# A change to a kernel

A Trainium2 kernel in Tile for eight cores. Each change is traced through the code before it is run; then its result is given, and at the end why.

## The inputs

From the reference program:

~~~python
kernel_name = 'mk_audio_tower_d1_tok_audfeat768_r4_4eade9'
~~~

The reference program's inputs, by name, type and shape, before any split over the cores:

~~~text
x: bfloat16 [128, 125, 192]
L0_tok_gamma: bfloat16 [192]
L0_tok_beta: bfloat16 [192]
L0_tok_w: bfloat16 [192]
L0_tok_b: bfloat16 [1]
L0_attn_w_qkv: bfloat16 [192, 2304]
L0_attn_w_out: bfloat16 [768, 192]
L0_attn_b_out: bfloat16 [192]
L0_ffn_shared_gate: bfloat16 [192, 384]
L0_ffn_shared_up: bfloat16 [192, 384]
L0_ffn_shared_down: bfloat16 [384, 192]
L0_ffn_routed_gate: bfloat16 [3, 192, 384]
L0_ffn_routed_up: bfloat16 [3, 192, 384]
L0_ffn_routed_down: bfloat16 [3, 384, 192]
L0_ffn_router_w: bfloat16 [192, 3]
L0_ffn_routing_bias: bfloat16 [3]
~~~

## The kernel

This version passes the check below. Parts that the changes do not touch are left out, as marked.

~~~python
import numpy as np
import ml_dtypes
from contextlib import ExitStack
import concourse.bass as bass
import concourse.tile as tile
from concourse import mybir
BF = mybir.dt.bfloat16
F32 = mybir.dt.float32
I32 = mybir.dt.int32
ACT = mybir.ActivationFunctionType
ALU = mybir.AluOpType
AX = mybir.AxisListType
ET = mybir.EngineType
NB, NT, KP, D = 16, 125, 87, 192
H, DH, E, I = 12, 64, 3, 384
HP = H // 2
INNER = H * DH
BS = [4, 4, 4, 4]
NG = len(BS)
OB = [sum(BS[:g]) for g in range(NG)]
MB = max(BS)
PM = 116
def gt(g):
    return BS[g] * KP
def nch(g):
    return -(-gt(g) // PM)
def cn(g):
    return -(-gt(g) // nch(g))
def c0(g, c):
    return min(c * cn(g), gt(g) - cn(g))
EPS = 1e-5
BIG = 1e26
TAB = "exp_and_others"
TAB0 = "natural_log_exp_and_others"
def input_shard_spec():
    return {"x": (("core_a", "core_b", "hbm"), None, None)}
def kernel(tc, ins, outs):
    nc = tc.nc
# ... lines 39 to 46 left out
    with ExitStack() as es:
        cp = es.enter_context(tc.sbuf_pool(name="const", bufs=1))
        wk = es.enter_context(tc.sbuf_pool(name="work", bufs=2))
        pp = es.enter_context(tc.psum_pool(name="ps", bufs=8))
        es.enter_context(tc.manual_schedule(engines={ET.PE, ET.Activation, ET.DVE, ET.Pool}))
        TT = nc.vector.tensor_tensor
        STT = nc.vector.scalar_tensor_tensor
        TS = nc.vector.tensor_scalar
        MM = nc.tensor.matmul
        def ps(dtype=F32):
            return pp.tile([128, 512 if dtype == F32 else 1024], dtype, name="bank", tag="bank")
        dma = nc.sync.dma_start
        cb = cp.tile([128, 128 + KP], BF, name="cb")
        tri = cp.tile([128, NT], F32, name="tri")
        x_sb = cp.tile([128, NB, D], BF, name="x_sb")
        gb = cp.tile([128, 3, D], BF, name="gb")
        b0 = cp.tile([128, 1], BF, name="b0")
        xv = x[:, :, :].rearrange("b n d -> n b d")
        def load_x(g):
            dma(out=x_sb[:NT, OB[g]:OB[g] + BS[g], :], in_=xv[:, OB[g]:OB[g] + BS[g], :])
        hb = BS[0] // 2
        dma(out=x_sb[:NT, 0:hb, :], in_=xv[:, 0:hb, :])
        dma(out=x_sb[:NT, hb:BS[0], :], in_=xv[:, hb:BS[0], :])
        dma(out=gb[:, 0, :], in_=ins["L0_tok_gamma"][:].partition_broadcast(128))
        dma(out=gb[:, 1, :], in_=ins["L0_tok_w"][:].partition_broadcast(128))
        dma(out=cb[:, :], in_=cb_d[:, :])
        dma(out=tri[:, :], in_=tri_d[:, :])
        dma(out=gb[:, 2, :], in_=ins["L0_tok_beta"][:].partition_broadcast(128))
        dma(out=b0[:, :], in_=ins["L0_tok_b"][:].partition_broadcast(128))
        load_x(1)
        wqkv = cp.tile([128, 2, 3 * INNER], BF, name="wqkv")
        dma(out=wqkv[:, 0, :], in_=ins["L0_attn_w_qkv"][0:128, :])
        dma(out=wqkv[64:128, 1, :], in_=ins["L0_attn_w_qkv"][128:192, :])
# ... lines 80 to 82 left out
        iota = cb[:, 128:128 + KP]
        dma(out=x_sb[NT:NT + 1, :, :], in_=ins["L0_attn_b_out"][:].partition_broadcast(NB).unsqueeze(0))
        wo = cp.tile([128, HP, D], BF, name="wo")
        dma(out=wo[:, :, :], in_=ins["L0_attn_w_out"][:, :].rearrange("(a p) d -> p a d", p=128))
        rw = cp.tile([128, 3, E], BF, name="rw")
        rwd = ins["L0_ffn_router_w"]
        dma(out=rw[:, 0, :], in_=rwd[0:128, :])
        dma(out=rw[0:64, 1, :], in_=rwd[128:192, :])
        dma(out=rw[64:128, 1, :], in_=rwd[0:64, :])
        dma(out=rw[:, 2, :], in_=rwd[64:192, :])
        rb = cp.tile([128, E], BF, name="rb")
        dma(out=rb[:, :], in_=ins["L0_ffn_routing_bias"][:].partition_broadcast(128))
        wgu = cp.tile([128, 2, 2, 4, I], BF, name="wgu")
        for j, nm in enumerate(("gate", "up")):
            s = ins["L0_ffn_shared_" + nm]
            r = ins["L0_ffn_routed_" + nm]
            dma(out=wgu[:, 0, j, 0, :], in_=s[0:128, :])
            dma(out=wgu[0:64, 1, j, 0, :], in_=s[128:192, :])
            dma(out=wgu[:, 0, j, 1:4, :], in_=r[:, 0:128, :].rearrange("e k i -> k e i"))
            dma(out=wgu[0:64, 1, j, 1:4, :], in_=r[:, 128:192, :].rearrange("e k i -> k e i"))
        wd = cp.tile([128, 4, 3, D], BF, name="wd")
        dma(out=wd[:, 0, :, :], in_=ins["L0_ffn_shared_down"][:, :].rearrange("(a p) d -> p a d", p=128))
        dma(out=wd[:, 1:4, :, :].rearrange("p e a d -> p (e a) d"),
            in_=ins["L0_ffn_routed_down"][:, :, :].rearrange("e (a p) d -> p (e a) d", p=128))
        ones = cp.tile([128, 1], BF, name="ones")
        P = cp.tile([128, NB, 2 * PM + KP], BF, name="P")
        V1 = [cp.tile([128, MB, H, DH + 1], BF, name=f"V{i}") for i in range(2)]
        zz = cp.tile([128, NB, H], F32, name="zz")
        am = cp.tile([128, 4], F32, name="am")
        fl = cp.tile([128, 1], F32, name="fl")
        epst = cp.tile([128, 1], F32, name="epst")
        nc.gpsimd.memset(epst[:, :], EPS)
        mhalf = cp.tile([128, MB], F32, name="mhalf")
        nmr = cp.tile([128, NB], F32, name="nmr")
        nc.gpsimd.memset(mhalf[:, :], -0.5)
        nc.gpsimd.memset(P[96:128, 0:BS[0], PM:PM + KP], 1.0)
        nc.vector.memset(wqkv[0:64, 1, :], 0.0)
        nc.vector.memset(V1[0][:, :, :, DH:], 1.0)
        warm = cp.tile([128, 512], BF, name="warm")
        nc.vector.memset(warm[:, :], 0.0)
        nc.gpsimd.memset(P[96:128, OB[1]:OB[2], PM:PM + KP], 1.0)
        nc.gpsimd.memset(V1[1][:, :, :, DH:], 1.0)
        nc.gpsimd.memset(ones[:, :], 1.0)
        nc.gpsimd.memset(fl[:, :], 0.0)
        nc.gpsimd.memset(P[:, 0:OB[1], PM + KP:], 0.0)
        nc.gpsimd.memset(P[96:128, OB[2]:, PM:PM + KP], 1.0)
        last = range(OB[NG - 1], NB)
        P3 = cp.tile([128, 3, 7 * KP], BF, name="P3")
        def fills():
            nc.gpsimd.memset(P[:, :, 0:PM], 0.0)
            nc.gpsimd.memset(P[:, OB[1]:, PM + KP:], 0.0)
            nc.gpsimd.memset(P3[:, :, 0:3 * KP], 0.0)
            nc.gpsimd.memset(P3[:, :, 4 * KP:], 0.0)
            nc.gpsimd.memset(P3[96:128, :, 3 * KP:4 * KP], 1.0)
            nc.gpsimd.memset(wgu[64:128, 1, :, :, :].bitcast(F32), 0.0)
        nc.scalar.preload_act_table_set(TAB0)
        gw = cp.tile([128, D], F32, name="gw")
        junk = cp.tile([128, 2, D], F32, name="junk")
        bw = cp.tile([128, D], F32, name="bw")
        gj = cp.tile([128, D], F32, name="gj")
        gsum = cp.tile([128, 1], F32, name="gsum")
        bsum = cp.tile([128, 1], F32, name="bsum")
        csum = cp.tile([128, 1], F32, name="csum")
        xn = cp.tile([128, NB, D], BF, name="xn")
        rank = cp.tile([128, NB], F32, name="rank")
        sc = cp.tile([128, NB], F32, name="sc")
        rstd = cp.tile([128, NB], F32, name="rstd")
        mv = cp.tile([128, NB, 2], F32, name="mv")
        G = [dict() for _ in range(NG)]
        MC = max(nch(g) for g in range(NG))
# ... lines 153 to 156 left out
        due = {}
        def defer(d, f):
            due.setdefault(ticks[0] + d, []).append(f)
        def run(fs):
            for f in fs:
                ticks[0] += 1
                for q in due.pop(ticks[0], []):
                    q()
                f()
        def chain(fs, first=1, per=1):
            for i, f in enumerate(fs):
                defer(first + i // per, f)
        def flush():
            while due:
                ticks[0] += 1
                for q in due.pop(ticks[0], []):
                    q()
        def sel_a(g, per=1):
# ... lines 175 to 178 left out
            dot = wk.tile([128, MB], F32, name="dot")
            st = wk.tile([128, MB, 6], F32, name="st")
            t = wk.tile([128, 6, MB], F32, name="tsm")
            ib = wk.tile([128, MB], I32, name="ib")
            s3 = wk.tile([128, 3, MB], BF, name="s3")
# ... lines 184 to 186 left out
            def bn(i):
                nc.vector.bn_stats(out=st[:n, i, :], in_=x_sb[:n, bs[i], :])
            def ag(i):
                nc.vector.bn_aggr(out=mv[:n, bs[i], :], in_=st[:n, i, :])
# ... lines 191 to 196 left out
            def sq():
                TT(out=y2, in0=y, in1=y, op=ALU.mult)
            def vy():
                STT(out=a, in0=var, scalar=EPS, in1=y2, op0=ALU.add, op1=ALU.mult)
            def wf():
                TS(out=a, in0=a, scalar1=-0.5, scalar2=1.5, op0=ALU.mult, op1=ALU.add)
            def yw():
                TT(out=y, in0=y, in1=a, op=ALU.mult)
# ... lines 205 to 244 left out
            B = lambda i: (lambda: bn(i))
            A = lambda i: (lambda: ag(i))
            T = lambda i: (lambda: dt(i))
# ... lines 248 to 262 left out
        def sel_b(g):
            bs = range(OB[g], OB[g] + BS[g])
            n = NT
            s3 = G[g]["s3"]
            if g == 0:
                sr = [ps() for _ in bs]
                row = lambda i: sr[i][:n, 0:n]
            else:
                sr = [ps() for _ in range(-(-BS[g] // 4))]
                row = lambda i: sr[i // 4][:n, (i % 4) * n:(i % 4 + 1) * n]
            for i, b in enumerate(bs):
                for k in range(3):
                    MM(row(i), lhsT=s3[:n, k, i:i + 1].to_broadcast([n, n]), rhs=ident[:n, :n], start=(k == 0), stop=(k == 2))
            jk = wk.tile([128, 2, NT], BF, name="jk")
            def rk(b, i):
                STT(out=jk[:n, i % 2], in0=row(i), scalar=sc[:n, b:b + 1], in1=tri[:n],
                    op0=ALU.subtract, op1=ALU.is_gt, accum_out=rank[:n, b:b + 1])
            def oh(b):
                TS(out=P[:n, b, PM:PM + KP], in0=iota[:n], scalar1=rank[:n, b:b + 1], scalar2=None, op0=ALU.is_equal)
                if g == NG - 1 and b - OB[g] < 3:
                    nc.gpsimd.tensor_copy(out=P3[:n, b - OB[g], 3 * KP:4 * KP], in_=P[:n, b, PM:PM + KP])
            for i, b in enumerate(bs):
                rk(b, i)
                if i > 0:
                    oh(b - 1)
            oh(bs[-1])
        def sel_c(g):
            n = NT
            T = gt(g)
            G[g]["xnT"] = xnT = wk.tile([128, 2, MB * KP], BF, name="xnT")
            for k in range(2):
                gx = ps()
                for i in range(BS[g]):
                    b = OB[g] + i
                    MM(gx[:, i * KP:(i + 1) * KP], lhsT=xn[:n, b, k * 64:k * 64 + 128], rhs=P[:n, b, PM:PM + KP],
                       start=True, stop=True)
                if k == 0 or g > 0:
                    nc.scalar.copy(out=xnT[:, k, 0:T], in_=gx[:, 0:T])
                else:
                    nc.vector.tensor_copy(out=xnT[:, k, 0:T], in_=gx[:, 0:T])
        def alloc_qkv(g):
            G[g]["qT"] = wk.tile([128, HP, MB * KP], BF, name="qT")
            G[g]["kT"] = wk.tile([128, HP, MB * KP], BF, name="kT")
            G[g]["oT"] = wk.tile([128, HP, MB * KP], BF, name="oT", bufs=3)
        def qk_unit(g, p):
            xnT = G[g]["xnT"]
            T = gt(g)
# ... lines 310 to 331 left out
        def at_r(g, u, mx=False):
            qT, kT = G[g]["qT"], G[g]["kT"]
            b, hf = divmod(u, 2)
            bs = slice(b * KP, (b + 1) * KP)
            w = 3 * KP
            def scores(T, a, bb, start):
                for j in range(3):
                    for par in range(2):
                        r = slice(par * 64, par * 64 + 64)
                        MM(T[par][:KP, j * KP:(j + 1) * KP], lhsT=a[r, hf * 3 + j, bs], rhs=bb[r, hf * 3 + j, bs],
                           start=start, stop=True, skip_group_check=not start)
            if mx:
                S = [ps(), ps()]
                scores(S, qT, kT, True)
                nm = wk.tile([128, 2, 3], BF, name="nm", bufs=1)
                for par in range(2):
                    nc.vector.tensor_reduce(out=nm[:KP, par], in_=S[par][:KP, 0:w].rearrange("p (j m) -> p j m", j=3),
                                            axis=AX.X, op=ALU.max, negate=True)
            T = [ps(), ps()]
            if mx:
                for par in range(2):
                    for j in range(3):
                        MM(T[par][:KP, j * KP:(j + 1) * KP], lhsT=nm[:KP, par, j:j + 1].to_broadcast([KP, KP]),
                           rhs=ident[:KP, :KP], start=(j == 0), stop=False, skip_group_check=True)
            scores(T, kT, qT, not mx)
            at = wk.tile([128, 2, w], BF, name="at", bufs=4)
            for par in range(2):
                nc.scalar.activation(out=at[:KP, par, :], in_=T[par][:KP, 0:w], func=ACT.Exp, scale=DH ** -0.5)
            G[g]["at", u] = at
        def at_c(g, u):
            at = G[g]["at", u]
            b, hf = divmod(u, 2)
            O = ps()
            for j in range(3):
                for par in range(2):
                    i = 2 * j + par
                    MM(O[:KP, i * (DH + 1):(i + 1) * (DH + 1)], lhsT=at[:KP, par, j * KP:(j + 1) * KP],
                       rhs=V1[g % 2][:KP, b, hf * 6 + i, :], start=True, stop=True)
            if hf == 0:
                G[g]["o", b] = wk.tile([128, H, DH], BF, name="o", bufs=3)
            Ov = O[:KP, 0:6 * (DH + 1)].rearrange("p (h d) -> p h d", h=6)
            hs = slice(hf * 6, hf * 6 + 6)
            z = zz[:KP, OB[g] + b, hs]
            nc.vector.reciprocal(out=z, in_=Ov[:, :, DH])
            ob = G[g]["o", b]
            defer(1, lambda: TT(out=ob[:KP, hs, :], in0=Ov[:, :, 0:DH], in1=z.unsqueeze(2).to_broadcast([KP, 6, DH]), op=ALU.mult))
        def at_x(g, b):
            o = G[g]["o", b]
            tp = ps(BF)
            for p in range(HP):
                nc.tensor.transpose(tp[:, p * 88:p * 88 + KP], in_=o[:KP, 2 * p:2 * p + 2, :].rearrange("p h d -> p (h d)"),
                                    identity=ident[:KP, :KP])
            nc.scalar.copy(out=G[g]["oT"][:, :, b * KP:(b + 1) * KP], in_=tp[:, 0:HP * 88].rearrange("p (a n) -> p a n", a=HP)[:, :, 0:KP])
        def alloc_ffn(g):
            G[g]["h"] = wk.tile([128, MC, D], F32, name="h", bufs=3)
            G[g]["hn"] = wk.tile([128, MC, 2 * D], BF, name="hn")
            G[g]["hnT"] = wk.tile([128, 3, MB * KP], BF, name="hnT")
            G[g]["lp"] = None
        def wout(g, c):
            n = cn(g)
            hp = ps()
            hs = hp[:n, 0:D]
            if g == NG - 1 and c < 2:
                bl = list(range((2 * n - 1) // KP + 1))
                pl = lambda b: P3[:NT + 1, b, 3 * KP - b * KP + c:3 * KP - b * KP + c + 2 * (n - 1) + 1:2]
                ol = lambda p: G[g]["oT"][:, p, c:c + 2 * (n - 1) + 1:2]
            else:
                t0 = c0(g, c)
                bl = list(range(t0 // KP, (t0 + n - 1) // KP + 1))
                pl = lambda b: P[:NT + 1, OB[g] + b, PM + t0 - b * KP:PM + t0 - b * KP + n]
                ol = lambda p: G[g]["oT"][:, p, t0:t0 + n]
            for i, b in enumerate(bl):
                MM(hs, lhsT=pl(b), rhs=x_sb[:NT + 1, OB[g] + b, :], start=(i == 0), stop=False)
            for p in range(HP):
                MM(hs, lhsT=ol(p), rhs=wo[:, p, :], start=False, stop=(p == HP - 1))
            st = wk.tile([128, 6], F32, name="st2")
            nc.vector.bn_stats(out=st[:n, :], in_=hs)
            nc.scalar.copy(out=G[g]["h"][:n, c, :], in_=hs)
            m2 = wk.tile([128, 4], F32, name="m2", bufs=4)
            def stat():
                nc.vector.bn_aggr(out=m2[:n, 0:2], in_=st[:n, :])
                rsqrt(m2[:n, 2:3], m2[:n, 1:2], m2[:n, 3:4])
                if g == NG - 1:
                    nc.gpsimd.tensor_scalar(out=m2[:n, 3:4], in0=m2[:n, 0:1], scalar1=m2[:n, 2:3], scalar2=-1.0,
                                            op0=ALU.mult, op1=ALU.mult)
            G[g]["m2", c] = m2
            if g == NG - 1:
                stat()
                chain([lambda: None, lambda: None, lambda: ln_a(g, c), lambda: ln_b(g, c)])
            else:
                chain([stat, lambda: None, lambda: None, lambda: ln_a(g, c), lambda: ln_b(g, c)])
        def ln_a(g, c):
            n = cn(g)
            h, m2 = G[g]["h"], G[g]["m2", c]
            hf = wk.tile([128, D], F32, name="hf", bufs=3)
# ... lines 427 to 432 left out
        def ln_b(g, c):
            n = cn(g)
            hn, hf = G[g]["hn"], G[g]["hf", c]
            (nc.vector if g == NG - 1 else nc.gpsimd).tensor_tensor(out=hn[:n, c, D:], in0=hf[:n], in1=hn[:n, c, 0:D], op=ALU.subtract)
        def tr(g, c):
            n = cn(g)
            hn, hnT = G[g]["hn"], G[g]["hnT"]
            tp = ps(BF)
            for k in range(3):
                nc.tensor.transpose(tp[:, k * PM:k * PM + n], in_=hn[:n, c, k * 128:(k + 1) * 128], identity=ident[:n, :n])
            nc.scalar.copy(out=hnT[:, :, c0(g, c):c0(g, c) + n], in_=tp[:, 0:3 * PM].rearrange("p (k n) -> p k n", k=3)[:, :, 0:n])
        def router(g):
            n = cn(g)
            NCH = nch(g)
            hnT = G[g]["hnT"]
            lp = ps()
            for c in range(NCH):
                for k in range(3):
                    MM(lp[:n, c * E:(c + 1) * E], lhsT=hnT[:, k, c0(g, c):c0(g, c) + n], rhs=rw[:, k, :],
                       start=(k == 0), stop=(k == 2))
            r = wk.tile([128, 4, MC, E], F32, name="r")[:, :, 0:NCH, :]
            m = wk.tile([128, 2, MC, 1], F32, name="m")[:, :, 0:NCH, :]
            TT(out=r[:n, 0], in0=lp[:n, 0:NCH * E].rearrange("p (c e) -> p c e", c=NCH),
               in1=rb[:n].unsqueeze(1).to_broadcast([n, NCH, E]), op=ALU.add)
            nc.scalar.activation(out=r[:n, 1], in_=r[:n, 0], func=ACT.Exp, scale=-1.0)
            G[g]["cw"] = cw = wk.tile([128, MC, E], F32, name="cw")[:, 0:NCH, :]
            kp = r[:n, 2]
            chain([
                lambda: TS(out=r[:n, 1], in0=r[:n, 1], scalar1=1.0, scalar2=None, op0=ALU.add),
                lambda: nc.vector.reciprocal(out=r[:n, 0], in_=r[:n, 1]),
                lambda: nc.vector.tensor_reduce(out=m[:n, 0], in_=r[:n, 0], axis=AX.X, op=ALU.min),
                lambda: TT(out=r[:n, 1], in0=r[:n, 0], in1=m[:n, 0].to_broadcast([n, NCH, E]), op=ALU.not_equal),
                lambda: TT(out=m[:n, 1], in0=r[:n, 1, :, 1:2], in1=r[:n, 1, :, 2:3], op=ALU.mult),
                lambda: (TS(out=kp[:, :, 0:1], in0=m[:n, 1], scalar1=-1.0, scalar2=1.0, op0=ALU.mult, op1=ALU.add),
                         STT(out=kp[:, :, 1:2], in0=m[:n, 1], scalar=1.0, in1=r[:n, 1, :, 2:3], op0=ALU.add, op1=ALU.subtract),
                         nc.vector.tensor_copy(out=kp[:, :, 2:3], in_=r[:n, 1, :, 2:3])),
                lambda: TT(out=r[:n, 1], in0=kp, in1=r[:n, 0], op=ALU.mult),
                lambda: nc.vector.tensor_reduce(out=m[:n, 0], in_=r[:n, 1], axis=AX.X, op=ALU.add),
                lambda: nc.vector.reciprocal(out=m[:n, 1], in_=m[:n, 0]),
                lambda: TS(out=r[:n, 3], in0=r[:n, 1], scalar1=0.5, scalar2=None, op0=ALU.mult),
                lambda: TT(out=cw[:n], in0=r[:n, 3], in1=m[:n, 1].to_broadcast([n, NCH, E]), op=ALU.mult)], per=2 if g == NG - 1 else 1)
        def gu_units(g):
            G[g]["hT"] = hT = wk.tile([128, 4, 3, MB * KP], BF, name="hT")
            T = gt(g)
            hnT = G[g]["hnT"]
            def unit(e, it):
                q = []
                for j in range(2):
                    q.append(ps())
                    for k in range(2):
                        MM(q[j][:, 0:T], lhsT=wgu[:, k, j, e, it * 128:(it + 1) * 128], rhs=hnT[:, k, 0:T],
                           start=(k == 0), stop=(k == 1))
                th = wk.tile([128, 4 * PM], F32, name="th", bufs=3)
                sg = wk.tile([128, 4 * PM], BF, name="sg", bufs=3)
                nc.scalar.activation(out=th[:, 0:T], in_=q[0][:, 0:T], func=ACT.Tanh, scale=0.5)
                if g == NG - 1:
                    pool = 2 if it == 0 and e < 3 else 1
                else:
                    pool = (0, 2, 1)[it] if e == 3 else (0, 2, 2)[it]
                if g == NG - 2 and 3 * e + it >= 7:
                    pool = min(pool, 1)
                if pool:
                    us = wk.tile([128, 4 * PM], BF, name="us", bufs=3)
                    nc.scalar.copy(out=us[:, 0:T], in_=q[1][:, 0:T])
                def fin():
                    if pool == 2:
                        nc.gpsimd.tensor_tensor(out=hT[:, e, it, 0:T], in0=us[:, 0:T], in1=sg[:, 0:T], op=ALU.mult)
                    elif pool:
                        TT(out=hT[:, e, it, 0:T], in0=us[:, 0:T], in1=sg[:, 0:T], op=ALU.mult)
                    else:
                        TT(out=hT[:, e, it, 0:T], in0=q[1][:, 0:T], in1=sg[:, 0:T], op=ALU.mult)
                defer(1, lambda: STT(out=sg[:, 0:T], in0=th[:, 0:T], scalar=1.0, in1=q[0][:, 0:T], op0=ALU.add, op1=ALU.mult))
                defer(2, fin)
            return [lambda e=e, it=it: unit(e, it) for e in range(4) for it in range(3)]
        def dn_units(g):
            hT, h, cw = G[g]["hT"], G[g]["h"], G[g]["cw"]
            n = cn(g)
            y = wk.tile([128, MC, D + 2], BF, name="y")
            def unit(c):
                dn = [ps(), ps()]
                for e in range(4):
                    for it in range(3):
                        MM(dn[e // 2][:n, (e % 2) * D:(e % 2 + 1) * D], lhsT=hT[:, e, it, c0(g, c):c0(g, c) + n],
                           rhs=wd[:, e, it, :], start=(it == 0), stop=(it == 2))
                a = wk.tile([128, D], F32, name="a", bufs=4)
                def acc(e):
                    STT(out=(y[:n, c, 0:D] if e == 3 else a[:n]), in0=dn[e // 2][:n, (e % 2) * D:(e % 2 + 1) * D],
                        scalar=(cw[:n, c, e - 1:e] if e else 0.5), in1=(a[:n] if e else h[:n, c, :]),
                        op0=ALU.mult, op1=ALU.add)
                if g == NG - 2:
                    nc.scalar.activation(out=a[:n], in_=dn[0][:n, 0:D], func=ACT.Copy, scale=0.5)
                    defer(1, lambda: nc.gpsimd.tensor_tensor(out=a[:n], in0=a[:n], in1=h[:n, c, :], op=ALU.add))
                    for e in range(1, 4):
                        defer(e + 1, lambda e=e: acc(e))
                    return
                acc(0)
                for e in range(1, 4):
                    defer(e, lambda e=e: acc(e))
            us = [lambda c=c: unit(c) for c in range(nch(g))]
            return us + [lambda: defer(4, lambda: send(g, y))]
        ov = out[:, :, :].rearrange("b k d -> (b k) d").rearrange("(r t) d -> t r d", r=8)
        def store(g, c, ev):
            s = c * cn(g) - c0(g, c)
            t0 = OB[g] * KP + c0(g, c)
            dma(out=ov[t0 + s:t0 + cn(g)], in_=ev[s:cn(g), :, 0:D])
        def send(g, y):
            ev = [wk.tile([128, 8, D + 2], BF, name=f"ev{c}") for c in range(nch(g))]
            es2 = ExitStack()
            cc = es2.enter_context(tc.collective(replica_groups=[list(range(8))],
                                                 shared_outs=[e[:cn(g), :, 0:D] for e in ev], sems=1))
            (recv,) = cc.sems
            inc = 0
            for c in range(nch(g)):
                inc += cc.remote_dma_broadcast_einops(ev[c][:cn(g), :, 0:D], y[:cn(g), c, 0:D], remote_sem=recv,
                                                      repeat="R p f -> S p R f")
            def rest():
                cc.wait_inc(recv, inc, acquire=[e[:cn(g), :, 0:D] for e in ev])
                es2.close()
                for c in range(nch(g)):
                    store(g, c, ev[c])
            defer(7 if g == NG - 2 else 8, rest)
        def finish(g):
            h, hnT = G[g]["h"], G[g]["hnT"]
            n = cn(g)
            W = [2 * n, n]
            hf = wk.tile([128, 4, 3, MB * KP], BF, name="hT")[:, :, :, :].rearrange("p e i t -> p (e i t)")
            hx = [hf[:, 0:24 * n].rearrange("p (f t) -> p f t", f=12), hf[:, 24 * n:36 * n].rearrange("p (f t) -> p f t", f=12)]
            ys = [wk.tile([128, 2 * D], BF, name="y0", bufs=1), wk.tile([128, D + 2], BF, name="y1", bufs=1)]
            ev = [wk.tile([128, 8, 2 * D], BF, name="evl0", bufs=1), wk.tile([128, 8, D + 2], BF, name="evl1", bufs=1)]
            G[g]["ev"] = ev[1]
            a = [wk.tile([128, D], F32, name=f"al{c}", bufs=1) for c in range(3)]
            stacks = [ExitStack(), ExitStack()]
            cc = {}
            op = {}
            ov2 = out[:, :, :].rearrange("b k d -> (b k) d").rearrange("(r t) d -> r t d", r=8)
            t0 = OB[g] * KP
            def glu(i, f0, nf, pool):
                w = W[i]
                q = [ps(), ps()]
                for j in range(2):
                    for m in range(nf):
                        e, it = divmod(f0 + m, 3)
                        for k in range(2):
                            MM(q[j][:, m * w:(m + 1) * w], lhsT=wgu[:, k, j, e, it * 128:(it + 1) * 128],
                               rhs=hnT[:, k, i * 2 * n:i * 2 * n + w], start=(k == 0), stop=(k == 1))
                w *= nf
                th = wk.tile([128, 4 * PM], F32, name="th", bufs=3)[:, 0:w]
                sg = wk.tile([128, 4 * PM], BF, name="sg", bufs=3)[:, 0:w]
                us = wk.tile([128, 4 * PM], BF, name="us", bufs=3)[:, 0:w]
                nc.scalar.activation(out=th, in_=q[0][:, 0:w], func=ACT.Tanh, scale=0.5)
                nc.scalar.copy(out=us, in_=q[1][:, 0:w])
                ho = hx[i][:, f0:f0 + nf, :].rearrange("p f w -> p (f w)")
                defer(1, lambda: STT(out=sg, in0=th, scalar=1.0, in1=q[0][:, 0:w], op0=ALU.add, op1=ALU.mult))
                defer(2, lambda: (nc.gpsimd if pool else nc.vector).tensor_tensor(out=ho, in0=us, in1=sg, op=ALU.mult))
            def down(e, c, its=(0, 1, 2), pool=False):
                dn = op[e, c] = op[e, c] if (e, c) in op else ps()
                i, cs = (0, slice(c * n, (c + 1) * n)) if c < 2 else (1, slice(0, n))
                for it in its:
                    MM(dn[:n, 0:D], lhsT=hx[i][:, 3 * e + it, cs], rhs=wd[:, e, it, :], start=(it == 0), stop=(it == 2))
                if its[-1] < 2:
                    return
                w = G[g]["cw"][:n, c, e - 1:e] if e else 0.5
                r = a[c][:n] if e else h[:n, c, :]
                o = a[c][:n] if e < 3 else ys[i][:n, (c % 2) * D:(c % 2 + 1) * D]
                if pool:
                    t = wk.tile([128, D], F32, name="td", bufs=2)
                    nc.scalar.activation(out=t[:n], in_=dn[:n, 0:D], func=ACT.Copy, scale=w)
                    defer(1, lambda: nc.gpsimd.tensor_tensor(out=o, in0=t[:n], in1=r, op=ALU.add))
                else:
                    STT(out=o, in0=dn[:n, 0:D], scalar=w, in1=r, op0=ALU.mult, op1=ALU.add)
            def flag():
                zf = zz[:KP].rearrange("p b h -> p (b h)")
                nc.vector.tensor_reduce(out=am[:KP, 0:1], in_=zf, axis=AX.X, op=ALU.max)
                nc.vector.tensor_reduce(out=am[:KP, 1:2], in_=zf, axis=AX.X, op=ALU.min)
                chain([lambda: (TS(out=am[:KP, 2:3], in0=am[:KP, 0:1], scalar1=BIG, scalar2=None, op0=ALU.is_lt),
                                TS(out=am[:KP, 3:4], in0=am[:KP, 1:2], scalar1=1.0 / BIG, scalar2=None, op0=ALU.is_gt)),
                       lambda: TT(out=am[:KP, 2:3], in0=am[:KP, 2:3], in1=am[:KP, 3:4], op=ALU.mult),
                       lambda: TS(out=fl[:KP], in0=am[:KP, 2:3], scalar1=-1.0, scalar2=1.0, op0=ALU.mult, op1=ALU.add),
                       lambda: nc.vector.tensor_copy(out=ys[1][:PM, D:], in_=fl[:PM].to_broadcast([PM, 2]))])
            def enter(i):
                cc[i] = stacks[i].enter_context(tc.collective(replica_groups=[list(range(8))], shared_outs=[ev[i][:n]], sems=1))
            def send(i):
                cc[i, 0] = cc[i].remote_dma_broadcast_einops(ev[i][:n], ys[i][:n, :], remote_sem=cc[i].sems[0], repeat="R p f -> S p R f")
            def recv(i):
                cc[i].wait_inc(cc[i].sems[0], cc[i, 0], acquire=[ev[i][:n]])
                stacks[i].close()
                if i == 0:
                    dma(out=ov2[:, t0:t0 + 2 * n, :].rearrange("r (p c) d -> p r (c d)", c=2), in_=ev[0][:n, :, :])
                else:
                    dma(out=ov2[:, t0 + 2 * n:t0 + 3 * n, :].rearrange("r p d -> p r d"), in_=ev[1][:n, :, 0:D])
            A = [lambda f=f: glu(0, 2 * f, 2, f < 2) for f in range(6)]
            B = [lambda e=e: glu(1, 3 * e, 3, False) for e in range(4)]
            dA = [[lambda e=e, c=c: down(e, c, pool=(e == 0 or (e == 1 and c == 0))) for c in range(2)] for e in range(4)]
            dB = [lambda e=e: down(e, 2, pool=e == 0) for e in range(3)]
            dB += [lambda: down(3, 2, (0, 1)), lambda: down(3, 2, (2,))]
            return A, B, dA, dB, flag, enter, send, recv
        def att(g, mx=False):
            nu = 2 * BS[g]
            def step(u):
                if u % 2 == 1 and u >= 3:
                    at_x(g, u // 2 - 1)
                if u == 6 and g < NG - 1:
                    wout(g, 0)
                at_c(g, u)
                if u + 2 < nu:
                    at_r(g, u + 2, mx)
            return [lambda u=u: step(u) for u in range(nu)]
        def post(g):
            ws = [lambda c=c: wout(g, c) for c in range(0 if g == NG - 1 else 1, nch(g))]
            return [lambda: at_x(g, BS[g] - 1)] + ws + [lambda c=c: tr(g, c) for c in range(nch(g))] + ([lambda: router(g)] if g < NG - 1 else [])
        def merge(a, b, ins=(), at=()):
            na, nb = len(a), len(b)
            r = []
            i = k = 0
            for j in range(nb + 1):
                while k < len(ins) and at[k] <= j:
                    r.append(ins[k])
                    k += 1
                while i < na and (2 * i + 1) * nb <= 2 * j * na:
                    r.append(a[i])
                    i += 1
                if j < nb:
                    r.append(b[j])
            return r + a[i:] + list(ins[k:])
        wp = ps()
        for _ in range(17):
            MM(wp[:, :], lhsT=warm[:, 0:128], rhs=warm[:, :], start=True, stop=True)
        sel_a(0)
        sel_b(0)
        sel_c(0)
        q0 = qkv_units(0)
        run([lambda: sel_a(1, 2)] + q0[:7] + [lambda: None, lambda: sel_b(1)] + q0[7:] + [lambda: sel_c(1), fills])
        nop = lambda: None
        run([lambda: at_r(0, 0), lambda: at_r(0, 1)])
        gu = dn = []
        L = [[], [1, 2, 4, 5, 7, 9, 11], [1, 2, 4, 5, 7, 9, 11], [1, 2, 3, 4, 5, 6, 7]]
        for g in range(NG):
            alloc_ffn(g)
            pre = [lambda: sel_a(g + 2, 2 if g == 0 else 1)] if g + 2 < NG else []
# ... lines 672 to 678 left out
            gu = gu_units(g - 1) if g > 0 else []
            late = []
            if g == NG - 1:
                gu, late = gu[:7], gu[7:]
            if g == 0:
                Q = qk[:8] + sel[:1] + qk[8:] + [nop] + sel[1:]
            else:
                Q = dn[:1] + qk[:1] + dn[1:2] + qk[1:2] + dn[2:] + qk[2:] + gu[:6] + sel[:1] + gu[6:10] + sel[1:] + gu[10:]
            nxt = [lambda: at_r(g + 1, 0), lambda: at_r(g + 1, 1)] if g + 1 < NG else []
            run(pre + merge(att(g), Q, post(g - 1) if g > 0 else (), L[g]) + nxt)
            dn = dn_units(g - 1) if 0 < g < NG - 1 else []
        gl = NG - 1
        R = lambda: router(gl)
        W = [lambda c=c: wout(gl, c) for c in range(3)]
        Tr = [lambda c=c: tr(gl, c) for c in range(3)]
        A, B, dA, dB, flag, enter, lsend, recv = finish(gl)
        run(late[:1] + [lambda: at_x(gl, BS[gl] - 1)] + W[:2] + late[1:3] + Tr[:1] + [flag] + late[3:4] + Tr[1:2] + W[2:] + late[4:])
        dl = dn_units(gl - 1)
        run(A[:2] + dl[:1] + A[2:3] + dl[1:2] + Tr[2:] + dl[2:] + [R] + A[3:4] + dA[0] + A[4:6] + dA[1]
            + B[:1] + dA[2] + [lambda: enter(0)] + B[1:2] + dA[3] + [lambda: lsend(0)] + B[2:3] + dB[:1] + B[3:] + dB[1:2]
            + [lambda: recv(0)] + dB[2:4] + [lambda: enter(1)] + dB[4:] + [lambda: lsend(1), lambda: recv(1)])
        flush()
        bp = ps()
        n = cn(gl)
        MM(bp[:1, 0:8], lhsT=ones[:n, 0:1], rhs=G[gl]["ev"][:n, :, D:D + 1].rearrange("p r o -> p (r o)"), start=True, stop=True)
        bad = cp.tile([1, 1], mybir.dt.int32, name="bad")
        nbf = cp.tile([1, 1], F32, name="nbf")
        nc.vector.tensor_reduce(out=nbf[:], in_=bp[:1, 0:8], axis=AX.X, op=ALU.add)
        nc.vector.tensor_copy(out=bad[:], in_=nbf[:])
        nbad = nc.values_load(bad[:1, :1], min_val=0, max_val=8 * 128)
        def fb_att(g):
            alloc_ffn(g)
            return [lambda: at_r(g, 0, True), lambda: at_r(g, 1, True)] + att(g, True) + [nop, nop] + sum([[f, nop, nop] for f in post(g) + ([lambda: router(g)] if g == NG - 1 else [])], [nop] * 6)
        with tc.If(nbad > 0):
            for g in range(NG):
                sel_c(g)
                for stage in (qkv_units, fb_att):
                    run(stage(g))
                    flush()
                if g < NG - 1:
                    run(gu_units(g))
                    flush()
                    run(dn_units(g))
                else:
                    A, B, dA, dB, flag, enter, lsend, recv = finish(g)
                    run([flag] + A + [nop] * 3 + sum(dA, []) + [nop, lambda: enter(0), lambda: lsend(0), lambda: recv(0)])
                    run(B + [nop] * 3 + dB + [nop, lambda: enter(1), lambda: lsend(1), lambda: recv(1)])
                flush()
~~~

## The check

Each version is built for the chip and then run in the instruction-level simulator with its race detector on. The run must end, and the outputs must be finite and agree with the reference within bounds. A version can fail by a data race, a semaphore race, a deadlock, NaN or inf, wrong values, a read of memory that it has not written, or a refusal by the build. The simulator fills memory that was never written with NaN and refuses most reads of bytes that still belong to an earlier tile. Tile gives a tile its slot at its first write; tiles of one tag take their slots in the order in which the code first writes them, while other ready work may be reordered; a deadlock over slots is found when the kernel is built. The race detector takes semaphore waits and drains, with what follows from them, as order. Queue order serves between TensorE's matmuls and transposes, except in the row-tile case below; on another engine it does not order a compute instruction's write after an earlier compute instruction's read, whatever the distance. It also counts as data races, when nothing orders them, two engines on one PSUM bank and 32-partition quadrant, reads included; two matmuls from different row tiles of one tiling mode into one bank and quadrant; and two Pool instructions in which different Q7 cores both read or both write the same 16 partitions, the cores being counted from each operand's start partition. A wait on an engine's compute instruction covers its earlier compute instructions. Most reads of SBUF or PSUM bytes last written under another tensor's name are refused, padding included.

## Change 1, to the kernel above

~~~diff
--- before.py
+++ after.py
@@ -20,6 +20,8 @@
 OB = [sum(BS[:g]) for g in range(NG)]
 MB = max(BS)
 PM = 116
+PL, PR = 2 * KP, 145
+PAIR = (2, 3)
 def gt(g):
     return BS[g] * KP
 def nch(g):
@@ -105,7 +107,7 @@
         dma(out=wd[:, 1:4, :, :].rearrange("p e a d -> p (e a) d"),
             in_=ins["L0_ffn_routed_down"][:, :, :].rearrange("e (a p) d -> p (e a) d", p=128))
         ones = cp.tile([128, 1], BF, name="ones")
-        P = cp.tile([128, NB, 2 * PM + KP], BF, name="P")
+        P = cp.tile([128, NB, PL + KP + PR], BF, name="P")
         V1 = [cp.tile([128, MB, H, DH + 1], BF, name=f"V{i}") for i in range(2)]
         zz = cp.tile([128, NB, H], F32, name="zz")
         am = cp.tile([128, 4], F32, name="am")
@@ -115,25 +117,20 @@
         mhalf = cp.tile([128, MB], F32, name="mhalf")
         nmr = cp.tile([128, NB], F32, name="nmr")
         nc.gpsimd.memset(mhalf[:, :], -0.5)
-        nc.gpsimd.memset(P[96:128, 0:BS[0], PM:PM + KP], 1.0)
+        nc.gpsimd.memset(P[96:128, 0:BS[0], PL:PL + KP], 1.0)
         nc.vector.memset(wqkv[0:64, 1, :], 0.0)
         nc.vector.memset(V1[0][:, :, :, DH:], 1.0)
         warm = cp.tile([128, 512], BF, name="warm")
         nc.vector.memset(warm[:, :], 0.0)
-        nc.gpsimd.memset(P[96:128, OB[1]:OB[2], PM:PM + KP], 1.0)
+        nc.gpsimd.memset(P[96:128, OB[1]:OB[2], PL:PL + KP], 1.0)
         nc.gpsimd.memset(V1[1][:, :, :, DH:], 1.0)
         nc.gpsimd.memset(ones[:, :], 1.0)
         nc.gpsimd.memset(fl[:, :], 0.0)
-        nc.gpsimd.memset(P[:, 0:OB[1], PM + KP:], 0.0)
-        nc.gpsimd.memset(P[96:128, OB[2]:, PM:PM + KP], 1.0)
-        last = range(OB[NG - 1], NB)
-        P3 = cp.tile([128, 3, 7 * KP], BF, name="P3")
+        nc.gpsimd.memset(P[:, 0:OB[1], PL + KP:], 0.0)
+        nc.gpsimd.memset(P[96:128, OB[2]:, PL:PL + KP], 1.0)
         def fills():
-            nc.gpsimd.memset(P[:, :, 0:PM], 0.0)
-            nc.gpsimd.memset(P[:, OB[1]:, PM + KP:], 0.0)
-            nc.gpsimd.memset(P3[:, :, 0:3 * KP], 0.0)
-            nc.gpsimd.memset(P3[:, :, 4 * KP:], 0.0)
-            nc.gpsimd.memset(P3[96:128, :, 3 * KP:4 * KP], 1.0)
+            nc.gpsimd.memset(P[:, :, 0:PL], 0.0)
+            nc.gpsimd.memset(P[:, OB[1]:, PL + KP:], 0.0)
             nc.gpsimd.memset(wgu[64:128, 1, :, :, :].bitcast(F32), 0.0)
         nc.scalar.preload_act_table_set(TAB0)
         gw = cp.tile([128, D], F32, name="gw")
@@ -278,9 +275,7 @@
                 STT(out=jk[:n, i % 2], in0=row(i), scalar=sc[:n, b:b + 1], in1=tri[:n],
                     op0=ALU.subtract, op1=ALU.is_gt, accum_out=rank[:n, b:b + 1])
             def oh(b):
-                TS(out=P[:n, b, PM:PM + KP], in0=iota[:n], scalar1=rank[:n, b:b + 1], scalar2=None, op0=ALU.is_equal)
-                if g == NG - 1 and b - OB[g] < 3:
-                    nc.gpsimd.tensor_copy(out=P3[:n, b - OB[g], 3 * KP:4 * KP], in_=P[:n, b, PM:PM + KP])
+                TS(out=P[:n, b, PL:PL + KP], in0=iota[:n], scalar1=rank[:n, b:b + 1], scalar2=None, op0=ALU.is_equal)
             for i, b in enumerate(bs):
                 rk(b, i)
                 if i > 0:
@@ -294,7 +289,7 @@
                 gx = ps()
                 for i in range(BS[g]):
                     b = OB[g] + i
-                    MM(gx[:, i * KP:(i + 1) * KP], lhsT=xn[:n, b, k * 64:k * 64 + 128], rhs=P[:n, b, PM:PM + KP],
+                    MM(gx[:, i * KP:(i + 1) * KP], lhsT=xn[:n, b, k * 64:k * 64 + 128], rhs=P[:n, b, PL:PL + KP],
                        start=True, stop=True)
                 if k == 0 or g > 0:
                     nc.scalar.copy(out=xnT[:, k, 0:T], in_=gx[:, 0:T])
@@ -391,14 +386,14 @@
             n = cn(g)
             hp = ps()
             hs = hp[:n, 0:D]
-            if g == NG - 1 and c < 2:
+            if g in PAIR and c < 2:
                 bl = list(range((2 * n - 1) // KP + 1))
-                pl = lambda b: P3[:NT + 1, b, 3 * KP - b * KP + c:3 * KP - b * KP + c + 2 * (n - 1) + 1:2]
+                pl = lambda b: P[:NT + 1, OB[g] + b, PL - b * KP + c:PL - b * KP + c + 2 * (n - 1) + 1:2]
                 ol = lambda p: G[g]["oT"][:, p, c:c + 2 * (n - 1) + 1:2]
             else:
                 t0 = c0(g, c)
                 bl = list(range(t0 // KP, (t0 + n - 1) // KP + 1))
-                pl = lambda b: P[:NT + 1, OB[g] + b, PM + t0 - b * KP:PM + t0 - b * KP + n]
+                pl = lambda b: P[:NT + 1, OB[g] + b, PL + t0 - b * KP:PL + t0 - b * KP + n]
                 ol = lambda p: G[g]["oT"][:, p, t0:t0 + n]
             for i, b in enumerate(bl):
                 MM(hs, lhsT=pl(b), rhs=x_sb[:NT + 1, OB[g] + b, :], start=(i == 0), stop=False)
@@ -507,7 +502,12 @@
         def dn_units(g):
             hT, h, cw = G[g]["hT"], G[g]["h"], G[g]["cw"]
             n = cn(g)
-            y = wk.tile([128, MC, D + 2], BF, name="y")
+            if g in PAIR:
+                ys = cm[0].ys[g]
+                yo = lambda c: ys[c // 2][:n, (c % 2) * D:(c % 2 + 1) * D]
+            else:
+                y = wk.tile([128, MC, D + 2], BF, name="y")
+                yo = lambda c: y[:n, c, 0:D]
             def unit(c):
                 dn = [ps(), ps()]
                 for e in range(4):
@@ -516,27 +516,31 @@
                            rhs=wd[:, e, it, :], start=(it == 0), stop=(it == 2))
                 a = wk.tile([128, D], F32, name="a", bufs=4)
                 def acc(e):
-                    STT(out=(y[:n, c, 0:D] if e == 3 else a[:n]), in0=dn[e // 2][:n, (e % 2) * D:(e % 2 + 1) * D],
+                    STT(out=(yo(c) if e == 3 else a[:n]), in0=dn[e // 2][:n, (e % 2) * D:(e % 2 + 1) * D],
                         scalar=(cw[:n, c, e - 1:e] if e else 0.5), in1=(a[:n] if e else h[:n, c, :]),
                         op0=ALU.mult, op1=ALU.add)
                 if g == NG - 2:
-                    nc.scalar.activation(out=a[:n], in_=dn[0][:n, 0:D], func=ACT.Copy, scale=0.5)
-                    defer(1, lambda: nc.gpsimd.tensor_tensor(out=a[:n], in0=a[:n], in1=h[:n, c, :], op=ALU.add))
-                    for e in range(1, 4):
-                        defer(e + 1, lambda e=e: acc(e))
+                    ts = [wk.tile([128, D], F32, name="td", bufs=4) for _ in range(2)]
+                    for e in range(2):
+                        nc.scalar.activation(out=ts[e][:n], in_=dn[0][:n, e * D:(e + 1) * D], func=ACT.Copy,
+                                             scale=cw[:n, c, 0:1] if e else 0.5)
+                    defer(1, lambda: nc.gpsimd.tensor_tensor(out=a[:n], in0=ts[0][:n], in1=h[:n, c, :], op=ALU.add))
+                    defer(2, lambda: nc.gpsimd.tensor_tensor(out=a[:n], in0=a[:n], in1=ts[1][:n], op=ALU.add))
+                    defer(3, lambda: acc(2))
+                    defer(4, lambda: acc(3))
                     return
                 acc(0)
                 for e in range(1, 4):
                     defer(e, lambda e=e: acc(e))
             us = [lambda c=c: unit(c) for c in range(nch(g))]
-            return us + [lambda: defer(4, lambda: send(g, y))]
+            return us if g in PAIR else us + [lambda: defer(4, lambda: send(g, y))]
         ov = out[:, :, :].rearrange("b k d -> (b k) d").rearrange("(r t) d -> t r d", r=8)
         def store(g, c, ev):
             s = c * cn(g) - c0(g, c)
             t0 = OB[g] * KP + c0(g, c)
             dma(out=ov[t0 + s:t0 + cn(g)], in_=ev[s:cn(g), :, 0:D])
         def send(g, y):
-            ev = [wk.tile([128, 8, D + 2], BF, name=f"ev{c}") for c in range(nch(g))]
+            ev = [wk.tile([128, 8, D + 2], BF, name=f"ev{c}", bufs=1) for c in range(nch(g))]
             es2 = ExitStack()
             cc = es2.enter_context(tc.collective(replica_groups=[list(range(8))],
                                                  shared_outs=[e[:cn(g), :, 0:D] for e in ev], sems=1))
@@ -550,22 +554,51 @@
                 es2.close()
                 for c in range(nch(g)):
                     store(g, c, ev[c])
-            defer(7 if g == NG - 2 else 8, rest)
+            defer(8, rest)
+        class Comm:
+            def __init__(self, gs):
+                self.gs = gs
+                self.ys = {g: [wk.tile([128, 2 * D], BF, name="yp0"), wk.tile([128, D + 2], BF, name="yp1")] for g in gs}
+                self.ev = {g: [wk.tile([128, 8, 2 * D], BF, name="evp0"), wk.tile([128, 8, D + 2], BF, name="evp1")] for g in gs}
+                self.n = cn(gs[0])
+                self.stack = ExitStack()
+                self.inc = {}
+            def enter(self):
+                self.cc = self.stack.enter_context(tc.collective(
+                    replica_groups=[list(range(8))], shared_outs=[self.part(g, i) for g in self.gs for i in range(2)],
+                    sems=2 * len(self.gs)))
+            def width(self, g, i):
+                return 2 * D if i == 0 else D + 2 * (g == NG - 1)
+            def part(self, g, i):
+                return self.ev[g][i][:self.n, :, 0:self.width(g, i)]
+            def sem(self, g, i):
+                return self.cc.sems[2 * self.gs.index(g) + i]
+            def send(self, g, i):
+                self.inc[g, i] = self.cc.remote_dma_broadcast_einops(
+                    self.part(g, i), self.ys[g][i][:self.n, 0:self.width(g, i)], remote_sem=self.sem(g, i), repeat="R p f -> S p R f")
+            def recv(self, g, i):
+                n = self.n
+                self.cc.wait_inc(self.sem(g, i), self.inc[g, i], acquire=[self.part(g, i)])
+                if (g, i) == (self.gs[-1], 1):
+                    self.stack.close()
+                t0 = OB[g] * KP
+                o = out[:, :, :].rearrange("b k d -> (b k) d").rearrange("(r t) d -> r t d", r=8)
+                if i == 0:
+                    dma(out=o[:, t0:t0 + 2 * n, :].rearrange("r (p c) d -> p r (c d)", c=2), in_=self.ev[g][0][:n, :, :])
+                else:
+                    dma(out=o[:, t0 + 2 * n:t0 + 3 * n, :].rearrange("r p d -> p r d"), in_=self.ev[g][1][:n, :, 0:D])
+            def steps(self, g):
+                return [lambda: self.send(g, 0), lambda: self.send(g, 1), lambda: self.recv(g, 0), lambda: self.recv(g, 1)]
+        cm = [None]
         def finish(g):
             h, hnT = G[g]["h"], G[g]["hnT"]
             n = cn(g)
             W = [2 * n, n]
             hf = wk.tile([128, 4, 3, MB * KP], BF, name="hT")[:, :, :, :].rearrange("p e i t -> p (e i t)")
             hx = [hf[:, 0:24 * n].rearrange("p (f t) -> p f t", f=12), hf[:, 24 * n:36 * n].rearrange("p (f t) -> p f t", f=12)]
-            ys = [wk.tile([128, 2 * D], BF, name="y0", bufs=1), wk.tile([128, D + 2], BF, name="y1", bufs=1)]
-            ev = [wk.tile([128, 8, 2 * D], BF, name="evl0", bufs=1), wk.tile([128, 8, D + 2], BF, name="evl1", bufs=1)]
-            G[g]["ev"] = ev[1]
+            ys = cm[0].ys[g]
             a = [wk.tile([128, D], F32, name=f"al{c}", bufs=1) for c in range(3)]
-            stacks = [ExitStack(), ExitStack()]
-            cc = {}
             op = {}
-            ov2 = out[:, :, :].rearrange("b k d -> (b k) d").rearrange("(r t) d -> r t d", r=8)
-            t0 = OB[g] * KP
             def glu(i, f0, nf, pool):
                 w = W[i]
                 q = [ps(), ps()]
@@ -595,7 +628,7 @@
                 r = a[c][:n] if e else h[:n, c, :]
                 o = a[c][:n] if e < 3 else ys[i][:n, (c % 2) * D:(c % 2 + 1) * D]
                 if pool:
-                    t = wk.tile([128, D], F32, name="td", bufs=2)
+                    t = wk.tile([128, D], F32, name="td", bufs=4)
                     nc.scalar.activation(out=t[:n], in_=dn[:n, 0:D], func=ACT.Copy, scale=w)
                     defer(1, lambda: nc.gpsimd.tensor_tensor(out=o, in0=t[:n], in1=r, op=ALU.add))
                 else:
@@ -609,37 +642,26 @@
                        lambda: TT(out=am[:KP, 2:3], in0=am[:KP, 2:3], in1=am[:KP, 3:4], op=ALU.mult),
                        lambda: TS(out=fl[:KP], in0=am[:KP, 2:3], scalar1=-1.0, scalar2=1.0, op0=ALU.mult, op1=ALU.add),
                        lambda: nc.vector.tensor_copy(out=ys[1][:PM, D:], in_=fl[:PM].to_broadcast([PM, 2]))])
-            def enter(i):
-                cc[i] = stacks[i].enter_context(tc.collective(replica_groups=[list(range(8))], shared_outs=[ev[i][:n]], sems=1))
-            def send(i):
-                cc[i, 0] = cc[i].remote_dma_broadcast_einops(ev[i][:n], ys[i][:n, :], remote_sem=cc[i].sems[0], repeat="R p f -> S p R f")
-            def recv(i):
-                cc[i].wait_inc(cc[i].sems[0], cc[i, 0], acquire=[ev[i][:n]])
-                stacks[i].close()
-                if i == 0:
-                    dma(out=ov2[:, t0:t0 + 2 * n, :].rearrange("r (p c) d -> p r (c d)", c=2), in_=ev[0][:n, :, :])
-                else:
-                    dma(out=ov2[:, t0 + 2 * n:t0 + 3 * n, :].rearrange("r p d -> p r d"), in_=ev[1][:n, :, 0:D])
-            A = [lambda f=f: glu(0, 2 * f, 2, f < 2) for f in range(6)]
+            A = [lambda f=f: glu(0, 2 * f, 2, False) for f in range(6)]
             B = [lambda e=e: glu(1, 3 * e, 3, False) for e in range(4)]
             dA = [[lambda e=e, c=c: down(e, c, pool=(e == 0 or (e == 1 and c == 0))) for c in range(2)] for e in range(4)]
-            dB = [lambda e=e: down(e, 2, pool=e == 0) for e in range(3)]
+            dB = [lambda e=e: down(e, 2, pool=False) for e in range(3)]
             dB += [lambda: down(3, 2, (0, 1)), lambda: down(3, 2, (2,))]
-            return A, B, dA, dB, flag, enter, send, recv
+            return A, B, dA, dB, flag
         def att(g, mx=False):
             nu = 2 * BS[g]
             def step(u):
                 if u % 2 == 1 and u >= 3:
                     at_x(g, u // 2 - 1)
-                if u == 6 and g < NG - 1:
+                if u == 6 and g not in PAIR:
                     wout(g, 0)
                 at_c(g, u)
                 if u + 2 < nu:
                     at_r(g, u + 2, mx)
             return [lambda u=u: step(u) for u in range(nu)]
         def post(g):
-            ws = [lambda c=c: wout(g, c) for c in range(0 if g == NG - 1 else 1, nch(g))]
-            return [lambda: at_x(g, BS[g] - 1)] + ws + [lambda c=c: tr(g, c) for c in range(nch(g))] + ([lambda: router(g)] if g < NG - 1 else [])
+            ws = [lambda c=c: wout(g, c) for c in range(nch(g))]
+            return ws[:g in PAIR] + [lambda: at_x(g, BS[g] - 1)] + ws[1:] + [lambda c=c: tr(g, c) for c in range(nch(g))] + [lambda: router(g)]
         def merge(a, b, ins=(), at=()):
             na, nb = len(a), len(b)
             r = []
@@ -665,7 +687,7 @@
         nop = lambda: None
         run([lambda: at_r(0, 0), lambda: at_r(0, 1)])
         gu = dn = []
-        L = [[], [1, 2, 4, 5, 7, 9, 11], [1, 2, 4, 5, 7, 9, 11], [1, 2, 3, 4, 5, 6, 7]]
+        L = [[], [1, 2, 4, 5, 7, 9, 11], [1, 2, 4, 5, 7, 9, 11], [0, 1, 1, 2, 3, 4, 5, 7]]
         for g in range(NG):
             alloc_ffn(g)
             pre = [lambda: sel_a(g + 2, 2 if g == 0 else 1)] if g + 2 < NG else []
@@ -691,16 +713,17 @@
         R = lambda: router(gl)
         W = [lambda c=c: wout(gl, c) for c in range(3)]
         Tr = [lambda c=c: tr(gl, c) for c in range(3)]
-        A, B, dA, dB, flag, enter, lsend, recv = finish(gl)
-        run(late[:1] + [lambda: at_x(gl, BS[gl] - 1)] + W[:2] + late[1:3] + Tr[:1] + [flag] + late[3:4] + Tr[1:2] + W[2:] + late[4:])
+        cm[0] = cc = Comm((gl - 1, gl))
+        A, B, dA, dB, flag = finish(gl)
+        run(late[:1] + [lambda: at_x(gl, BS[gl] - 1)] + W[:2] + late[1:3] + [cc.enter] + Tr[:1] + [flag] + late[3:4] + Tr[1:2] + W[2:] + late[4:])
         dl = dn_units(gl - 1)
-        run(A[:2] + dl[:1] + A[2:3] + dl[1:2] + Tr[2:] + dl[2:] + [R] + A[3:4] + dA[0] + A[4:6] + dA[1]
-            + B[:1] + dA[2] + [lambda: enter(0)] + B[1:2] + dA[3] + [lambda: lsend(0)] + B[2:3] + dB[:1] + B[3:] + dB[1:2]
-            + [lambda: recv(0)] + dB[2:4] + [lambda: enter(1)] + dB[4:] + [lambda: lsend(1), lambda: recv(1)])
+        s2, s3 = cc.steps(gl - 1), cc.steps(gl)
+        run(A[:2] + dl[:1] + A[2:3] + dl[1:2] + Tr[2:] + dl[2:] + [R] + A[3:4] + dA[0] + A[4:5] + s2[:1] + A[5:6] + s2[1:2] + dA[1]
+            + B[:1] + dA[2] + s2[2:] + B[1:2] + dA[3] + s3[:1] + B[2:3] + dB[:1] + B[3:] + dB[1:] + s3[1:])
         flush()
         bp = ps()
         n = cn(gl)
-        MM(bp[:1, 0:8], lhsT=ones[:n, 0:1], rhs=G[gl]["ev"][:n, :, D:D + 1].rearrange("p r o -> p (r o)"), start=True, stop=True)
+        MM(bp[:1, 0:8], lhsT=ones[:n, 0:1], rhs=cc.ev[gl][1][:n, :, D:D + 1].rearrange("p r o -> p (r o)"), start=True, stop=True)
         bad = cp.tile([1, 1], mybir.dt.int32, name="bad")
         nbf = cp.tile([1, 1], F32, name="nbf")
         nc.vector.tensor_reduce(out=nbf[:], in_=bp[:1, 0:8], axis=AX.X, op=ALU.add)
@@ -708,19 +731,24 @@
         nbad = nc.values_load(bad[:1, :1], min_val=0, max_val=8 * 128)
         def fb_att(g):
             alloc_ffn(g)
-            return [lambda: at_r(g, 0, True), lambda: at_r(g, 1, True)] + att(g, True) + [nop, nop] + sum([[f, nop, nop] for f in post(g) + ([lambda: router(g)] if g == NG - 1 else [])], [nop] * 6)
+            return [lambda: at_r(g, 0, True), lambda: at_r(g, 1, True)] + att(g, True) + [nop, nop] + sum([[f, nop, nop] for f in post(g)], [nop] * 6)
         with tc.If(nbad > 0):
             for g in range(NG):
                 sel_c(g)
                 for stage in (qkv_units, fb_att):
                     run(stage(g))
                     flush()
+                if g in PAIR:
+                    cm[0] = Comm((g,))
                 if g < NG - 1:
                     run(gu_units(g))
                     flush()
                     run(dn_units(g))
                 else:
-                    A, B, dA, dB, flag, enter, lsend, recv = finish(g)
-                    run([flag] + A + [nop] * 3 + sum(dA, []) + [nop, lambda: enter(0), lambda: lsend(0), lambda: recv(0)])
-                    run(B + [nop] * 3 + dB + [nop, lambda: enter(1), lambda: lsend(1), lambda: recv(1)])
+                    A, B, dA, dB, flag = finish(g)
+                    run([flag] + A + [nop] * 3 + sum(dA, []))
+                    flush()
+                    run(B + [nop] * 3 + dB)
                 flush()
+                if g in PAIR:
+                    run([cm[0].enter] + cm[0].steps(g))
~~~

### Trace

1. Hunks in order.
- Constants: `PL, PR = 174, 145`, `PAIR = (2, 3)`.
- `P` widens from 319 to 406 columns; `P3`, its memsets and its Pool copy go; `sel_c` and `oh` use `PL`.
- `wout`: groups 2 and 3 take step-2 slices of `P` and `oT` for chunks 0 and 1.
- `dn_units`: group 2 writes `yp0`/`yp1`; two ACT products in `td` (bufs 4), two Pool adds, two DVE accumulations.
- `send`: `ev0..2` get `bufs=1`; `rest` is always 8 ticks later.
- `Comm`: tiles `yp0`, `yp1`, `evp0`, `evp1`, one collective with four semaphores.
- `finish`: loses its own tiles and collectives; some Pool work moves to DVE.
- `att`/`post`/`L[3]`: `wout(2, 0)` moves into `post(2)`; the router is always in `post`.
- Final run and fallback: rescheduled around `Comm`.

2. Indices of `P`. `gt`=348, `nch`=3, `cn`=116. For a pair, `bl` is range(231//87+1) = 0, 1, 2. With `pl` at b=0, c=1, the slice runs 175 to end 406, exactly the width. At b=1 it starts at 87+c, at b=2 at c. Column `PL - b*KP + t` hits the one-hot block 174..260 only for tokens of batch b. Chunk 2 has t0=232 and batches 2, 3: starts 232 and 145, ends 348 and 261. Groups 0 and 1, chunk 1: starts 203 and 116. All are inside.

3. Who writes those columns? `P[:, 0:OB[1], PL + KP:]` and, in `fills`, `P[:, :, 0:PL]` and `P[:, OB[1]:, PL + KP:]` zero both sides. Rows 96..127 of 174..260 get 1.0, then `oh` overwrites rows 0..124. Row 125, the bias row, stays 1. `wout` reads rows 0..125, all written, before which `fills` is traced. The removed `P3` copy has no remaining reader.

4. Does the step-2 token order carry through? `h[p, c]` is token 2p+c for c<2. `ol` uses the same step, `hnT` stores chunk after chunk, and `router` and `dn_units` index by chunk. `yo(0)`, `yo(1)` fill halves of `yp0`, `yo(2)` fills `yp1`. The store's `"r (p c) d -> p r (c d)", c=2` puts half c of partition p at token 2p+c. The values line up.

5. `post(2)` is now wout0, at_x(3), wout1, wout2, tr0, tr1, tr2, router: eight items for the eight entries of `L[3]`. `post(0)` and `post(1)` have seven for seven, since `ws[:False]` is empty and `att` still calls `wout(g, 0)` at u=6. `wout(2, 0)` and `wout(2, 1)` need batches 0..2, and `at_x(2, 2)` ran at u=7 of the previous loop. `wout2` follows `at_x(2, 3)`.

6. Could `tr` be traced before `ln_b` writes `hn`? The chain puts `ln_b` at tick +5. The length of `qk` at g=3 is in lines 672 to 678, left out. With 13 items in `Q`, ticks are wout0 1, Q0 2, at_x 3, wout1 4, att0 5, Q1 6, wout2 7, Q2 8, tr0 9, att1 10, Q3 11, tr1 12, Q4 13, tr2 14. `ln_b` falls at 6, 9 and 12. With 21 items, wout2 is 6 and tr0, tr1, tr2 are 9, 11, 14, against 6, 9, 11. `run` pops due work before `f()`. The order holds, and `tr2` moves earlier relative to `gu` (entry 5 against 6).

7. Final run, ticks: A0 1, A1 2, dl0 3, A2 4, dl1 5, Tr2 6, dl2 7, R 8, A3 9, dA0 10-11, A4 12, send(2,0) 13, A5 14, send(2,1) 15, dA1 16-17, B0 18, dA2 19-20, recv(2) 21-22, B1 23, dA3 24-25, send(3,0) 26, B2 27, dB0 28, B3 29, dB1.. 30-33, send(3,1) 34, recv(3) 35-36. Is `yp0` complete when sent? `acc(3)` of dl0, dl1, dl2 is at 7, 9, 11, before 13 and 15. `dA3` writes the other `yp0` directly at 24-25. The last `down` writes `yp1` at 33.

8. Inputs of those: the last router step is at 14 (two per tick), `cw` is first used at 16. A4's products are at 14 for dA2 at 19; A5's at 16 for dA3 at 24. B3's are at 31 for `down(3, 2, (0, 1))` at 32. The group 2 router is a whole run earlier than its ACT use as scale.

9. New group 2 arithmetic: `0.5*dn0 + h`, plus `cw0*dn1`, then `acc(2)`, `acc(3)`. All four terms appear once. The Pool adds read SBUF tiles only; ACT reads PSUM. Both Pool operands start at partition 0, so each core keeps its own 16 partitions. ACT's per-partition scale is a legal pointer operand, as the Trainium skill on ScalarE states.

10. Slots: `td` has four; dl2 writes its pair at tick 7, after the Pool reads of dl0's pair at 4 and 5 were traced. `a` is first written on Pool in unit order. Bank `dn[0]` is now released right after the ACT reads, sooner than before. No cycle appears. `ev0..2` with one slot: group 0's store is traced in loop 2, group 1's send in loop 3.

11. Flag columns: `flag` writes `ys[1][:PM, D:]` for 116 rows, equal to n. `width(3, 1)` is D+2, so the send reads and delivers them; `bp` reads `cc.ev[gl][1][:n, :, D:D + 1]` after `recv(3, 1)`. For group 2 the width is D, written by `acc(3)`. In `yp1`, group 3 is first written before group 2; two slots serve both.

12. Semaphores: `2 * index + i` gives each of four transfers its own; each is waited for once, with its own `inc` and `acquire`. `close()` comes at recv(3,1), after all four waits. The stores of the first three parts are issued while the collective is open, each after `wait_inc(..., acquire=[self.part(g, i)])` on just those bytes. Nothing printed forbids that, though the builder's treatment is unseen.

13. Space. Added: yp 2312, evp 18496, two td 1536, P 2784 = 25128 bytes. Removed: P3 3654, y0/y1 1156, evl 9248, ev slots 9312 = 23370. Net growth is 1758. Printed tiles come to about 72.4 KB of large constants, 128.5 KB of work, about 3 KB small and padding: about 204 to 206 KB against about 212,800 bytes. Lines 80 to 82 and `sel_a` are partly unseen; several KB remain for them.

14. Fallback: `Comm((2,))` precedes `dn_units(2)`, `Comm((3,))` precedes `finish(3)`. Each `flush()` comes before enter, sends and receives. `post` steps are three ticks apart, so tr0 is twelve ticks after wout0 and tr2 nine after wout2. `hx` and the `a` chains are spaced as in step 7.

15. Forecast: no fault follows from the printed lines. The riskiest new access is the store from `evp0` of group 2 inside the still-open collective; the line that closes it is `self.cc.wait_inc(self.sem(g, i), self.inc[g, i], acquire=[self.part(g, i)])`, on a semaphore of its own. Remaining doubt is the builder's rule for that and the unseen part of the space total. The change should pass.

Verdict before the run: it passes the check (chance of passing: 73 in 100).

### Result

The version passed the check.

## Why change 1 passed

A near version read memory that it had not written, or went out of bounds:

~~~text
concourse.bass_interp.WorkerFailure: Worker process crashed during simulation: 4 (exit code 1), 8 (exit code 1)
Worker 4 raised RuntimeError: Attempt to read data for sbuf tensor yp1_2471 (id: 274) accessed memory that's partially uninitialized
(The other workers' errors are in this exception's `raised`, and on stderr.)
~~~

From that version to this one:

~~~diff
--- before.py
+++ after.py
@@ -566,14 +566,18 @@
             def enter(self):
                 self.cc = self.stack.enter_context(tc.collective(
-                    replica_groups=[list(range(8))], shared_outs=[e[:self.n] for g in self.gs for e in self.ev[g]],
+                    replica_groups=[list(range(8))], shared_outs=[self.part(g, i) for g in self.gs for i in range(2)],
                     sems=2 * len(self.gs)))
+            def width(self, g, i):
+                return 2 * D if i == 0 else D + 2 * (g == NG - 1)
+            def part(self, g, i):
+                return self.ev[g][i][:self.n, :, 0:self.width(g, i)]
             def sem(self, g, i):
                 return self.cc.sems[2 * self.gs.index(g) + i]
             def send(self, g, i):
                 self.inc[g, i] = self.cc.remote_dma_broadcast_einops(
-                    self.ev[g][i][:self.n], self.ys[g][i][:self.n, :], remote_sem=self.sem(g, i), repeat="R p f -> S p R f")
+                    self.part(g, i), self.ys[g][i][:self.n, 0:self.width(g, i)], remote_sem=self.sem(g, i), repeat="R p f -> S p R f")
             def recv(self, g, i):
                 n = self.n
-                self.cc.wait_inc(self.sem(g, i), self.inc[g, i], acquire=[self.ev[g][i][:n]])
+                self.cc.wait_inc(self.sem(g, i), self.inc[g, i], acquire=[self.part(g, i)])
                 if (g, i) == (self.gs[-1], 1):
                     self.stack.close()
~~~

The most breakable place is the send of group 2's second part. `yp1` is `[128, D + 2]`, that is 194 columns, but only group 3's flag, `out=ys[1][:PM, D:]`, writes columns 192 and 193. Group 2's `acc(3)` writes `ys[c // 2][:n, (c % 2) * D:(c % 2 + 1) * D]`, which for c=2 is columns 0 to 191.

The line that keeps it right is `return 2 * D if i == 0 else D + 2 * (g == NG - 1)`. `send` reads `self.ys[g][i][:self.n, 0:self.width(g, i)]`: 192 columns for group 2 and 194 for group 3, all written. `part` gives destination, `shared_outs` and `acquire=` the same width. The store takes only `0:D`, and the flag sum reads column `D` of group 3 alone.

The near version sent `self.ys[g][i][:self.n, :]` for both groups, so group 2's two flag columns were read unwritten. The message says so: `yp1_2471` "partially uninitialized". It does not name the group; group 2 is likely, since group 3's tile is written in full. The deciding rule comes from the check's text and the message: most reads of unwritten bytes are refused, this send's source among them.

The early store inside the open collective is held by `acquire=[self.part(g, i)]`: `wait_inc` itself holds no engine, but this core's later reads of those buffers wait for the count.

On a chip. No chip run of this version is shown, and a pass in the simulator leaves that open.

The trace in hindsight. The forecast was right. Step 11 decided it: "For group 2 the width is D, written by `acc(3)`", which is exactly what the near version got wrong.

Step 14 is false where it says "`hx` and the `a` chains are spaced as in step 7". In the fallback `sum(dA, [])` puts `dA[1]` two ticks after `dA[0]`, where step 7 has 16 against 10, six ticks. The order still holds, as the Pool add is deferred by one tick.

Step 6 assumed lengths for `Q`, and step 13 left lines 80 to 82 and parts of `sel_a` uncounted. The pass settles that the space fits and that the builder accepts stores while the collective is open.

To carry over. When one class comes to send tiles for several groups and only one group fills the extra columns, check for each group that the source slice of the send covers only columns which that group writes, and that destination, `shared_outs` and `acquire=` use the same width.
